# A change to a kernel

A Trainium2 kernel in raw Bass. Each change is traced through the code before it is run; then its result is given, and at the end why.

## The inputs

The reference program's inputs, by name, type and shape:

~~~text
L0_attn_hidden_states: float32 [4, 1024, 256]
L0_attn_Wq: float32 [256, 256]
L0_attn_bq: float32 [256]
L0_attn_Wk: float32 [256, 256]
L0_attn_bk: float32 [256]
L0_attn_Wv: float32 [256, 256]
L0_attn_bv: float32 [256]
L0_attn_Wo: float32 [256, 256]
L0_attn_bo: float32 [256]
L0_attn_emb_rel_k: float32 [1, 9, 16]
L0_attn_emb_rel_v: float32 [1, 9, 16]
L0_ffn_gate_w: float32 [256, 8]
L0_ffn_gate_b: float32 [8]
L0_ffn_w1: float32 [8, 256, 1024]
L0_ffn_w3: float32 [8, 256, 1024]
L0_ffn_w2: float32 [8, 1024, 256]
~~~

## The kernel

This version passes the check below. Parts that the changes do not touch are left out, as marked.

~~~python
import concourse.bass as bass
from concourse import mybir
from contextlib import ExitStack
F32 = mybir.dt.float32
BF16 = mybir.dt.bfloat16
F16 = mybir.dt.float16
ALU = mybir.AluOpType
ACT = mybir.ActivationFunctionType
AX = mybir.AxisListType
P = 128
NB, L, E = 4, 1024, 256
H, D = 16, 16
T = NB * L
NT = T // P
TB = L // P
KC = E // P
CH = 512
NC = T // CH
CT = CH // P
W = 4
NM = 2 * W + 1
HG = 4
NG = NB * H // HG
VW = 32
PARTS = 2
# ... lines 26 to 46 left out
def after(eng, sem, value):
    if not (isinstance(value, int) and value <= 0):
        eng.wait_ge(sem, value)
def scratch(nc):
    def dram(name, shape, dt):
        return nc.dram_tensor(name, shape, dt, kind="Internal").ap()
    return dict(
# ... lines 54 to 57 left out
        vx=dram("vx_rows", [T, H * VW], F32),
        sq=dram("q_parts", [PARTS, NB, H // HG, HG, D, L], F16),
        sk=dram("k_parts", [PARTS, NB, H // HG, HG, D, L], F16),
# ... lines 61 to 63 left out
def norm_and_project(nc, c, dr, x, Wq, bq, Wk, bk, Wv, bv, rel_k, gate_w, gate_b, band, dst, meta, spare, table, iota_e, slot_expert, size, w1, w3, wsum):
    with ExitStack() as ctx:
# ... lines 66 to 86 left out
        xnT = sb("xnT", [P, 2, KC, CH])
        qkT = sb("qkT", [P, 2 * KC, CH])
# ... lines 89 to 97 left out
        part = [sb(f"part{i}", [P, 2 * KC, CH], F16) for i in range(PARTS)]
        vrow = sb("vrow", [P, CT, E])
        vx = sb("vx", [P, CT, H, VW])
        qrow = sb("qrow", [P, CT, E])
        krow = sb("krow", [P, CT, E])
        pT = ps("pT", [P, 2, CH])
        pqk = ps("pqk", [P, 2 * KC, CH])
        pv = ps("pv", [P, 2, CH])
# ... lines 106 to 129 left out
        with nc.Block() as block:
            @block.sync
            def _(sp):
# ... lines 133 to 154 left out
                def put_part(n, b, u, p):
                    sp.wait_ge(part_ok[p], n + 1)
                    for a, parts in enumerate((dr["sq"], dr["sk"])):
                        for k in range(KC):
                            rows = parts[p, b, 2 * k:2 * k + 2, :, :, u * CH:(u + 1) * CH].rearrange("g h d c -> (g h d) c")
                            sp.dma_start(rows, part[p][:, a * KC + k, :]).then_inc(st_part[p], 16)
                def chunk(n, u, b):
# ... lines 162 to 165 left out
                    sp.dma_start(rows_view(dr["vx"])[n], vx[:].rearrange("p i h v -> p i (h v)")).then_inc(st_v, 16)
# ... lines 167 to 182 left out
            def _(pool):
                nc.gpsimd.memset(full[:], 1.0).then_inc(full_ok, 1)
                nc.gpsimd.memset(zpad[:], 0.0).then_inc(const_ok, 1)
                nc.gpsimd.memset(vx[:], 0.0).then_inc(const_ok, 1)
                pool.wait_ge(const_ok, 2)
                nc.gpsimd.memset(vx[:, :, :, D:D + 1], 1.0).then_inc(const_ok, 1)
# ... lines 189 to 201 left out
            def _(dve):
                def normed(n):
# ... lines 204 to 221 left out
                    after(dve, tp_ok, n)
                    after(dve, st_xn, 16 * n)
# ... lines 224 to 227 left out
                def values(n):
                    dve.wait_ge(v_ok, n + 1)
                    after(dve, st_v, 32 * n)
                    for u in range(2):
                        src = pv[:, u, :].rearrange("p (i e) -> p i e", i=2)
                        b = bvb[:].rearrange("p (o e) -> p o e", o=1).broadcast_to([P, 2, E])
                        nc.vector.tensor_tensor(vrow[:, 2 * u:2 * u + 2, :], src, b, ALU.add)
                        for i in range(2):
                            last = nc.vector.tensor_tensor(
                                vx[:, 2 * u + i, :, 0:D], src[:, i, :].rearrange("p (h d) -> p h d", d=D),
                                bvb[:].rearrange("p (h d) -> p h d", d=D), ALU.add)
                    last.then_inc(v_out, 1)
# ... lines 240 to 251 left out
                def chunk(n, u, b):
                    if not isinstance(n, int) or n + 1 < NC:
                        normed(n + 1)
                    values(n)
                    dve.wait_ge(part_ok[0], n + 1)
                    after(dve, st_part[1], 16 * 2 * KC * n)
                    for a in range(2):
                        rows = slice(a * KC, (a + 1) * KC)
                        last = nc.vector.scalar_tensor_tensor(out=part[1][:, rows, :], in0=qkT[:, rows, :], scalar=size[:, a:a + 1],
                                                              in1=part[0][:, rows, :], op0=ALU.mult, op1=ALU.subtract)
# ... lines 262 to 293 left out
            def _(act):
# ... lines 295 to 302 left out
                def chunk(n, u, b):
# ... lines 304 to 308 left out
                    after(act, part_ok[1], n)
# ... lines 310 to 315 left out
                    after(act, st_part[0], 16 * 2 * KC * n)
                    for a in range(2):
                        rows = slice(a * KC, (a + 1) * KC)
                        last = nc.scalar.activation(part[0][:, rows, :], qkT[:, rows, :], ACT.Copy, scale=size[:, a:a + 1])
# ... lines 320 to 323 left out
                    after(act, st_rows, 32 * n)
# ... lines 325 to 333 left out
                def load_weights(n):
                    after(act, wsum_ok, 2 * n)
# ... lines 336 to 357 left out
            def _(pe):
                def columns(n):
                    pe.wait_ge(xn_ok, n + 1)
                    after(pe, xnT_ok, n)
# ... lines 362 to 365 left out
                def chunk(n, u, b):
                    pe.wait_ge(xnT_ok, n + 1)
                    for a in range(2 * KC):
                        m = a % KC
                        if m == 0:
                            after(pe, (qrow_ok, krow_ok)[a // KC], n)
# ... lines 372 to 375 left out
                    after(pe, rel_out, n)
# ... lines 377 to 414 left out
def attention(nc, c, dr, band, bmax, neg, oa, dst, meta, spare):
    XS = 2 * TB * HG
# ... lines 417 to 420 left out
    X1 = TB * HG
    B1, B2, BP = 2, 3, 4
    with ExitStack() as ctx:
# ... lines 424 to 431 left out
        qs = sb("qs", [P, 2, HG, L], F16)
        ks = sb("ks", [P, 2, HG, L], F16)
        lows, highs = slice(0, ROWS), slice(SIDE, STACK + ROWS)
        vx = sb("vx", [P, 2, TB, HG * VW])
        pr = sb("pr", [P, BP, HG, CH])
        mx = sb("mx", [P, HG, TB])
        seen = sb("seen", [P, 2, L], BF16)
        mb = sb("mb", [P, HG, TB])
        mparts = sb("mparts", [P, 4, HG, TB], F16)
        mt = sb("mt", [2 * HG * TB, P], F16)
        ot = sb("ot", [P, CH])
# ... lines 443 to 453 left out
        s2 = ps("s2", [P, B2, CH])
        po = ps("po", [P, CH])
# ... lines 456 to 459 left out
        s2_ok, exp_ok, pv_ok, ot_ok, otT_ok, oa_ok = (
            sem("s2_ok"), sem("exp_ok"), sem("pv_ok"), sem("ot_ok"), sem("otT_ok"), sem("oa_ok"))
# ... lines 462 to 464 left out
        vd = dr["vx"].rearrange("(b i p) (g v) -> b g p i v", p=P, i=TB, v=HG * VW)
        def turn(u, n):
            return (u * XS + n) % B2
        def freed(g, u, n):
            return g * XS + n - 2 + (1 if u == 0 and n < 2 else 0)
        def value_turn(k):
            half, i = k // TB, k % TB
            return half * TB * HG + max(3 * i + 11, HG * (i + 1) + 2)
        def far_pieces(tile, half):
            pieces = []
            for r in range(2):
                first = tile * P + r * SIDE - W
                a, b = max(first, half * CH), min(first + SIDE + 2 * W, half * CH + CH)
                if a < b:
                    pieces.append((r, a - half * CH, b - a, a - (tile * P - W)))
# ... lines 480 to 485 left out
        with nc.Block() as block:
            @block.sync
            def _(sp):
                def load1(g, u):
                    for dst, src, parts in ((qs, sq, Q_PARTS), (ks, sk, K_PARTS)):
                        for j, part in enumerate(parts):
                            sp.dma_start(dst[j * D:(j + 1) * D, u], src[g, part]).then_inc(in1[u], 16)
                def load2(g, b, gg, u):
                    for dst, src, parts in ((qs, sq, Q_PARTS), (ks, sk, K_PARTS)):
                        for j, part in enumerate(parts):
                            sp.dma_start(dst[STACK + j * D:STACK + (j + 1) * D, u], src[g, part]).then_inc(in2[u], 16)
                    sp.dma_start(vx[:, u], vd[b, gg]).then_inc(vin[u], 16)
                def maximum(g, u):
                    sp.wait_ge(mt_ok, g + 1)
                    for j in range(MROWS):
                        sp.dma_start(qs[SIDE + j:SIDE + j + 1, u].rearrange("o h (i t) -> o (h i) t", t=P),
                                     mt[j * HG * TB:(j + 1) * HG * TB, :]).then_inc(m_in, 16)
# ... lines 503 to 513 left out
                def step(g, b2, g2, u, more1=True, more2=True):
# ... lines 515 to 518 left out
                    if more2:
                        sp.wait_ge(pv_ok, 2 * TB * (g + 1))
# ... lines 521 to 542 left out
            def _(pool):
# ... lines 544 to 551 left out
                    if t < TB + 2:
                        pool.wait_ge(win_early[u], 32 * (k + 1))
                    else:
                        pool.wait_ge(win_in[u], 32 * (k + 1 - (TB + 2) // 2))
                    held = kw[:, u, :].rearrange("p (m e) -> p m e", m=NM)
                    nc.gpsimd.tensor_tensor(held, held, qw[:, u:u + 1, :].broadcast_to([P, NM, E]), ALU.mult).then_inc(mul_ok, 1)
                def fold(t, u):
                    terms = kw[:, u, :].rearrange("p (q d) -> p q d", d=D)
                    pool.wait_ge(mul_ok, t + 1)
                    for f in range(FOLDS):
                        w = D >> (f + 1)
                        if f < FOLDS - 1:
                            nc.gpsimd.tensor_tensor(terms[:, :, 0:w], terms[:, :, 0:w], terms[:, :, w:2 * w],
                                                    ALU.add).then_inc(fold_ok, 1)
                            pool.wait_ge(fold_ok, (FOLDS - 1) * (t - TB) + f + 1)
                        else:
                            nc.gpsimd.tensor_tensor(dot[:, u, :].rearrange("p (q o) -> p q o", o=1), terms[:, :, 0:w],
                                                    terms[:, :, w:2 * w], ALU.add).then_inc(sum_ok, 1)
                    pool.wait_ge(sum_ok, t - TB + 1)
                def add_to_band(t, u):
                    scores = band[:, t, :, :].rearrange("p m h -> p (m h)")
                    nc.gpsimd.tensor_tensor(scores, scores, dot[:, u, :], ALU.add).then_inc(band_ok, 1)
                    pool.wait_ge(band_ok, t + 1)
                def load_rows(m):
                    after(pool, sent[m % 2], 2 * CT * 16 * (m // 2))
                    pool.dma_start(xn[:, m % 2, :, 0:E], xn_v[m]).then_inc(xn_in[m % 2], 16)
                    nc.gpsimd.tensor_copy(xn[:, m % 2, :, E:XE], meta[:, m * CT:(m + 1) * CT, :]).then_inc(meta_ok, 1)
                def send(t):
                    m = t // CT
                    if t == 0:
                        pool.wait_ge(zero_out, 16 * N_ZERO)
                    if t % CT == 0:
                        if 1 < m + 1 < NC:
                            load_rows(m + 1)
                        pool.wait_ge(xn_in[m % 2], 16 * (m // 2 + 1))
                        pool.wait_ge(meta_ok, m + 1)
                    for k in range(2):
                        nc.gpsimd.indirect_dma_start(
                            out=dr["xs"], out_offset=bass.IndirectOffsetOnAxis(ap=dst[:, t, k:k + 1], axis=0),
                            in_=xn[:, m % 2, t % CT, :], in_offset=None).then_inc(sent[m % 2], 16)
                load_rows(0)
                load_rows(1)
                products(0, 0, 0)
                for t in range(TB):
                    if t < TB - 1:
                        products(t + 1, (t + 1) % 2, (t + 1) // 2)
                    pool.wait_ge(part_ok, PIECES * (t + 1))
                    add_to_band(t, t % 2)
                for t in range(TB, NT):
                    pool.wait_ge(mparts_ok, (t - TB) // 2 + 1)
                    products(t, t % 2, t // 2)
                    fold(t, t % 2)
                    if t < NT - 2:
                        load_window(pool, t + 2, t % 2, win_in)
                    add_to_band(t, t % 2)
                for t in range(NT):
                    send(t)
                for u in range(2):
                    pool.wait_ge(sent[u], 16 * NT)
            @block.tensor
            def _(pe):
                def pass1(g, u, n):
                    n, half = n // 2, n % 2
                    h, i, buf = n // TB, n % TB, n % B1
                    if half == 0:
                        if n == MT or n == 0 and isinstance(g, int) and g == 1:
                            after(pe, mt_ok, g)
                        after(pe, mx_ok, g * X1 + n - B1 + 1)
                    last = nc.tensor.matmul(s1[:, buf, half * CH:(half + 1) * CH], qs[lows, u, h, i * P:(i + 1) * P],
                                            ks[lows, u, h, half * CH:(half + 1) * CH], start=True, stop=True, tile_position=(0, 0))
                    if half == 1:
                        last.then_inc(s1_ok, 1)
                def pass2(g, u, n):
                    half, i, h, bank = n // (TB * HG), n // HG % TB, n % HG, turn(u, n)
                    after(pe, exp_ok, freed(g, u, n))
                    far = far_pieces(i, half)
                    last = nc.tensor.matmul(s2[:, bank, :], ks[highs, u, h, i * P:(i + 1) * P],
                                            qs[highs, u, h, half * CH:(half + 1) * CH],
                                            start=True, stop=not far, tile_position=(SIDE, 0))
                    for x, (r, a, m, j) in enumerate(far):
# ... lines 632 to 647 stand in the diff
                        last = nc.tensor.transpose(po[:, i * P:(i + 1) * P], ot[:, i * P:(i + 1) * P], c["ident"][:])
                    last.then_inc(otT_ok, 1)
                def maximum_rows(g, ahead=True):
                    pe.wait_ge(mparts_ok, g + 1)
                    if ahead:
                        pe.wait_ge(mx_ok, (g + 1) * X1 + MT - 1)
                    nc.tensor.transpose(s1[:, 0, 0:P // 2].bitcast(F16), mparts[:].rearrange("p j h i -> p (j h i)"),
                                        c["ident16"][:]).then_inc(mt_ps_ok, 1)
                def group(g, u, k, carried=True, groups_behind=2):
                    def first_pass(j):
                        if j < XS:
                            pass1(g + 1, 1 - u, j)
                        elif groups_behind > 1:
                            if j == XS:
                                pe.wait_ge(in1[u], 16 * N_STACK * (k + 1))
                            pass1(g + 2, u, j - XS)
                    pe.wait_ge(in2[u], 16 * N_STACK * k)
                    pe.wait_ge(vin[u], 16 * k)
                    pe.wait_ge(m_in, 16 * MROWS * (g + 1))
                    if not carried:
                        pe.wait_ge(in1[1 - u], 16 * N_STACK * (k + u))
                    done = LEAD if carried else 0
                    for n in range(XS):
                        pass2(g, u, n)
                        if groups_behind:
                            upto = min(LEAD + n + 1, XS + LEAD) if carried else (
                                min(XS, -(-XS * (n + 1) // (XS - LEAD))) + max(0, n + 1 - (XS - LEAD)))
# ... lines 675 to 689 stand in the diff
                pe.wait_ge(in1[0], 16 * N_STACK)
                for n in range(XS):
                    pass1(0, 0, n)
                maximum_rows(0, False)
                group(0, 0, 1, carried=False)
                with pe.Fori(0, NG // 2 - 2) as r:
                    group(2 * r + 1, 1, r + 1)
                    group(2 * r + 2, 0, r + 2)
# ... lines 698 to 704 stand in the diff
                CHAIN = 3
                bmax_v = bmax[:].rearrange("p (b i) (g h) -> p b g h i", i=TB, h=HG)
                neg_v = neg[:].rearrange("p (b i) (g h) -> p b g h i", i=TB, h=HG)
                def channel_sums(t, u, piece):
                    M = NM // PIECES
                    if piece == 0:
                        dve.wait_ge(mul_ok, t + 1)
                        after(dve, band_ok, t - 1)
                    nc.vector.tensor_reduce(
                        dot[:, u, piece * M * H:(piece + 1) * M * H],
                        kw[:, u, piece * M * E:(piece + 1) * M * E].rearrange("p (q d) -> p q d", d=D),
                        AX.X, ALU.add).then_inc(part_ok, 1)
                def band_maximum(t):
                    dve.wait_ge(band_ok, t + 1)
                    nc.vector.tensor_reduce(bmax[:, t, :], band[:, t, :, :].rearrange("p m h -> p h m"),
                                            AX.X, ALU.max).then_inc(bmax_ok, 1)
                def maxima(b, v):
                    def link(ins, k):
                        ins.then_inc(chain, 1)
                        dve.wait_ge(chain, g * CHAIN + k)
                    g, u = NG // NB * b + v, v % 2
                    g0 = g == 0
                    for n in range(X1):
                        h, i, buf = n // TB, n % TB, n % B1
                        if g0 and n % HG > 0:
                            channel_sums(n // HG, n // HG % 2, n % HG - 1)
                        elif g0 and n // HG > 1:
                            band_maximum(n // HG - 2)
                        elif not g0 and n in (X1 // 2, X1 - 4) and TB + 2 * (g - 1) < NT:
                            band_maximum(TB + 2 * (g - 1) + (0 if n == X1 // 2 else 1))
                        dve.wait_ge(s1_ok, g * X1 + n + 1)
                        nc.vector.tensor_tensor_reduce(
                            out=seen[:, buf, :], in0=s1[:, buf, :], in1=c["hide"][:, (TB - 1 - i) * P:(TB - 1 - i) * P + L],
                            scale=1.0, scalar=LOW, op0=ALU.add, op1=ALU.max, accum_out=mx[:, h, i:i + 1]).then_inc(mx_ok, 1)
                    if g0:
                        band_maximum(TB - 2)
                        band_maximum(TB - 1)
                    dve.wait_ge(mx_ok, (g + 1) * X1)
                    dve.wait_ge(bmax_ok, TB * (b + 1))
                    link(nc.vector.scalar_tensor_tensor(out=mb[:], in0=bmax_v[:, b, v], scalar=SPREAD ** 2, in1=mx[:],
                                                        op0=ALU.mult, op1=ALU.max), 1)
                    link(nc.vector.tensor_scalar(mparts[:, 0], mb[:], -1.0 / ONE, None, ALU.mult), 2)
                    link(nc.vector.scalar_tensor_tensor(out=mparts[:, 1], in0=mb[:], scalar=-1.0 / ONE, in1=mparts[:, 0],
                                                        op0=ALU.mult, op1=ALU.subtract), 3)
                    nc.vector.tensor_tensor(neg_v[:, b, v], mparts[:, 0], mparts[:, 1], ALU.add).then_inc(mparts_ok, 1)
                nc.vector.memset(mparts[:], 0.0).then_inc(zeros_ok, 1)
                dve.wait_ge(zeros_ok, 1)
                for b in range(NB):
                    for v in range(NG // NB):
                        maxima(b, v)
                dve.wait_ge(mparts_ok, NG)
                nc.vector.tensor_scalar(neg[:], neg[:], ONE / SPREAD ** 2, None, ALU.mult).then_inc(mparts_ok, 1)
                dve.wait_ge(mparts_ok, NG + 1)
                nc.vector.tensor_tensor(band[:], band[:], neg[:].rearrange("p n (o h) -> p n o h", o=1).broadcast_to(
                    [P, NT, NM, H]), ALU.add)
            @block.scalar
            def _(act):
                def copy_sums(g, half):
                    act.wait_ge(pv_ok, 2 * TB * g + TB * (half + 1))
                    nc.scalar.copy(ot[:], po[:]).then_inc(ot_ok, 1)
                oa_v = oa[:].rearrange("p (b s i) (g h) v -> p b s g i h v", i=CT, s=2, h=HG)
                def keep_rows(b, v, half):
                    act.wait_ge(otT_ok, 2 * (NG // NB * b + v) + half + 1)
                    nc.scalar.copy(oa_v[:, b, half, v],
                                   po[:].rearrange("p (i h v) -> p i h v", h=HG, v=VW)[:, :, :, 0:D + 1]).then_inc(oa_ok, 1)
                def keep_maximum(g):
                    act.wait_ge(mt_ps_ok, g + 1)
                    after(act, m_in, 16 * MROWS * g)
                    nc.scalar.copy(mt[:], s1[0:2 * HG * TB, 0, 0:P // 2].bitcast(F16)).then_inc(mt_ok, 1)
                def exps(b, v, before=None):
                    g, u = NG // NB * b + v, v % 2
                    for n in range(XS):
                        k = n // HG
                        act.wait_ge(s2_ok, g * XS + n + 1)
                        if n % HG == 0:
                            after(act, pv_ok, g * 2 * TB + k - BP + 1)
                        nc.scalar.activation(pr[:, k % BP, n % HG], s2[:, turn(u, n)], ACT.Exp,
                                             scale=SPREAD ** -2).then_inc(exp_ok, 1)
                        if n == 3 and before:
                            copy_sums(g - 1, 1)
                        if n == 8 and before:
                            keep_rows(*before, 1)
                        if n == TB * HG + 3:
                            copy_sums(g, 0)
                        if n == TB * HG + 8:
                            keep_rows(b, v, 0)
                        if n == XS - MLEAD - 1 and not (isinstance(b, int) and g == NG - 1):
                            keep_maximum(g + 1)
                final = NG // NB - 1
# ... lines 794 to 803 left out
                copy_sums(NG - 1, 1)
# ... lines 805 to 933 left out
def finish_and_experts(nc, c, dr, x, Wo, bo, rel_v, band, oa, w1, w3, w2, table, iota_e, slot_expert, wsum):
    with ExitStack() as ctx:
# ... lines 936 to 974 left out
        py = ps("py", [P, ST, CH])
# ... lines 976 to 1038 left out
        with nc.Block() as block:
            @block.sync
            def _(sp):
# ... lines 1042 to 1046 left out
                def load_split(s, m):
                    after(sp, wl_ok, 2 * NPC * s - (NPC if m == 0 else 0))
# ... lines 1049 to 1069 left out
            def _(pool):
# ... lines 1071 to 1084 left out
                def products(t, u, k):
                    pool.wait_ge(v_in[u], 32 * (k + 1))
                    after(pool, res_ok, t - 1)
                    nc.gpsimd.tensor_tensor(xb[:, u, :], xt[:, u, :], bob[:], ALU.add)
                    after(pool, on_ok, t - 1)
# ... lines 1090 to 1118 left out
            def _(pe):
                def columns(s, u, k):
                    pe.wait_ge(x_in[u], 16 * (k + 1))
                    after(pe, xl_ok, s)
# ... lines 1123 to 1126 left out
                def hidden(s, u, f):
                    before = f - PA if f >= PA else max(g for g in range(FC) if g % PA == f % PA) - FC
                    after(pe, h_ok, s * FC + before + 1)
# ... lines 1130 to 1135 left out
                def outputs(s, u, f):
                    pe.wait_ge(h_ok, s * FC + f + 1)
                    if f == 0:
                        after(pe, y_ok, s)
# ... lines 1140 to 1144 left out
                def exp_columns(t, j):
                    pe.wait_ge(e_ok, t + 1)
                    after(pe, ont_ok, t)
                    nc.tensor.transpose(pcol[:, 0, 0:P], e[:, j, 0:P], c["ident"][:])
                    nc.tensor.transpose(pcol[0:R1, 0, P:2 * P], e[:, j, P:P + R1], c["ident"][:]).then_inc(et_ps_ok, 1)
                def relative(t, j):
# ... lines 1151 to 1153 left out
                    after(pe, on_ok, t)
                    after(pe, res_ok, t)
# ... lines 1156 to 1199 left out
            def _(act):
# ... lines 1201 to 1203 left out
                def split_high(s, u, m, piece):
# ... lines 1205 to 1207 left out
                    k, cols = piece // 2, slice(piece % 2 * w, (piece % 2 + 1) * w)
                    nc.scalar.activation(wh[:, u, m, k, cols], ws[:, m, k, cols], ACT.Copy,
                                         scale=up[:, m, bass.ds(s, 1)]).then_inc(wh_ok, 1)
                def keep_outputs(s, u, k):
                    act.wait_ge(y_ps, s + 1)
                    act.wait_ge(gate_ok, s + 1)
                    after(act, y_out[u], 32 * k)
# ... lines 1215 to 1217 left out
                def take_exps(t, u):
                    after(act, on_ok, t - 1)
# ... lines 1220 to 1227 left out
                def slot(s, u, k, tiles=True):
# ... lines 1229 to 1237 left out
                    for f in range(FC):
                        act.wait_ge(a_ok, s * FC + f + 1)
                        after(act, h_ok, s * FC + f - 1)
# ... lines 1241 to 1256 left out
            def _(dve):
# ... lines 1258 to 1269 left out
                def window_sum(t, j, part):
                    dve.wait_ge(prod_ok, t + 1)
                    cols = slice(part * P, (part + 1) * P)
                    link(nc.vector.tensor_reduce(o1[:, cols], prod[:, j, :, cols].rearrange("p m e -> p e m"), AX.X, ALU.add))
                def rows(t, j):
# ... lines 1275 to 1278 left out
                    after(dve, att_ok, t)
# ... lines 1280 to 1282 left out
                    after(dve, on_ps_ok, t - 1)
# ... lines 1284 to 1294 left out
                def split_low(s, u, m, piece):
                    dve.wait_ge(wh_ok, 2 * NPC * s + NPC * m + piece + 1)
                    w = F // 2
                    k, cols = piece // 2, slice(piece % 2 * w, (piece % 2 + 1) * w)
                    nc.vector.scalar_tensor_tensor(out=wl[:, u, m, k, cols], in0=ws[:, m, k, cols], scalar=up[:, m, bass.ds(s, 1)],
                                                   in1=wh[:, u, m, k, cols], op0=ALU.mult, op1=ALU.subtract).then_inc(wl_ok, 1)
                def rows_of(s, u, k):
                    dve.wait_ge(x_in[u], 16 * (k + 1))
                    after(dve, y_out[u], 32 * k)
# ... lines 1304 to 1473 left out
~~~

## The check

Each version is built for the chip and then run in the instruction-level simulator with its race detector on. The run must end, and the outputs must be finite and agree with the reference within bounds. A version can fail by a data race, a semaphore race, a deadlock, NaN or inf, wrong values, a read of memory that it has not written, or a refusal by the build. The simulator fills memory that was never written with NaN and refuses most reads of bytes that still belong to an earlier tile. The race detector takes semaphore waits and drains, with what follows from them, as order. Queue order serves between TensorE's matmuls and transposes, except in the row-tile case below; on another engine it does not order a compute instruction's write after an earlier compute instruction's read, whatever the distance. It also counts as data races, when nothing orders them, two engines on one PSUM bank and 32-partition quadrant, reads included; two matmuls from different row tiles of one tiling mode into one bank and quadrant; and two Pool instructions in which different Q7 cores both read or both write the same 16 partitions, the cores being counted from each operand's start partition. A wait on an engine's compute instruction covers its earlier compute instructions. Most reads of SBUF or PSUM bytes last written under another tensor's name are refused, padding included.

## Change 1, to the kernel above

~~~diff
--- before.py
+++ after.py
@@ -632,16 +632,19 @@
                         last = nc.tensor.matmul(s2[:, bank, a:a + m], c["eye"][SIDE:P, r, :], c["far"][SIDE:P, r, j:j + m],
                                                 start=False, stop=(x == len(far) - 1), tile_position=(SIDE, 0))
                     last.then_inc(s2_ok, 1)
-                def values(g, u, k):
+                def values(g, u, k, part):
                     half, i = k // TB, k % TB
-                    pe.wait_ge(exp_ok, g * XS + HG * (k + 1))
-                    if i == 0:
-                        after(pe, oa_ok, 2 * g + half)
+                    cols = slice(part * (CH // 2), (part + 1) * (CH // 2))
+                    if part == 0:
+                        pe.wait_ge(exp_ok, g * XS + HG * (k + 1))
+                        if i == 0:
+                            after(pe, oa_ok, 2 * g + half)
                     for h in range(HG):
-                        last = nc.tensor.matmul(po[h * VW:(h + 1) * VW, :], vx[:, u, i, h * VW:(h + 1) * VW],
-                                                pr[:, k % BP, h, :], start=(i == 0), stop=(i == TB - 1),
+                        last = nc.tensor.matmul(po[h * VW:(h + 1) * VW, cols], vx[:, u, i, h * VW:(h + 1) * VW],
+                                                pr[:, k % BP, h, cols], start=(i == 0 and part == 0), stop=(i == TB - 1 and part == 1),
                                                 tile_position=(0, h * VW))
-                    last.then_inc(pv_ok, 1)
+                    if part == 1:
+                        last.then_inc(pv_ok, 1)
                 def output_rows(g, half):
                     pe.wait_ge(ot_ok, 2 * g + half + 1)
                     for i in range(CT):
@@ -675,15 +678,17 @@
                             while done < upto:
                                 first_pass(done)
                                 done += 1
-                        if n == 2 and carried:
-                            values(g - 1, 1 - u, 2 * TB - 1)
+                        if n in (2, 3) and carried:
+                            values(g - 1, 1 - u, 2 * TB - 1, n - 2)
                         if n == 7 and carried:
                             output_rows(g - 1, 1)
                         if n == TB * HG + 7:
                             output_rows(g, 0)
                         for kk in range(2 * TB - 1):
                             if n == value_turn(kk):
-                                values(g, u, kk)
+                                values(g, u, kk, 0)
+                            if n == value_turn(kk) + (1 if kk % TB == TB - 1 else 2):
+                                values(g, u, kk, 1)
                         if n == XS - MLEAD and groups_behind:
                             maximum_rows(g + 1, groups_behind > 1)
                 pe.wait_ge(ones_ok, 2)
@@ -698,7 +703,8 @@
                 group(NG - 3, 1, NG // 2 - 1)
                 group(NG - 2, 0, NG // 2, groups_behind=1)
                 group(NG - 1, 1, NG // 2, groups_behind=0)
-                values(NG - 1, 1, 2 * TB - 1)
+                values(NG - 1, 1, 2 * TB - 1, 0)
+                values(NG - 1, 1, 2 * TB - 1, 1)
                 output_rows(NG - 1, 1)
             @block.vector
             def _(dve):
~~~

### Trace

1. The hunks in order.
- `values` gains `part`. Its matmuls now write `po[h*VW:(h+1)*VW, cols]` with `cols` 256 wide and read `pr[:, k % BP, h, cols]`. The start flag needs `part == 0`, the stop flag `part == 1`. The waits on `exp_ok` and `oa_ok` stand under part 0, the increment of `pv_ok` under part 1.
- `group`: the carried call is made at n = 2 (part 0) and n = 3 (part 1). Each `kk` in `range(2 * TB - 1)` issues part 0 at `value_turn(kk)` and part 1 one or two turns later.
- Tail: the last `values` is called twice. The PSUM bank is that of `po`. The semaphores are `exp_ok`, `oa_ok` and `pv_ok`.

2. Accumulation: does part 1 at i = 0, with start False, add onto stale sums? Head h writes partitions 32h to 32h+31, one quadrant. Part 0 at i = 0 has start True. The Trainium skill's PSUM page says that such a matmul clears the bits over the whole 2 KiB bank on the quadrants it writes. `po` is [P, 512] fp32, so columns 256 to 511 come out with clear bits, and part 1 overwrites there. At i = 1 both halves have set bits and add. Part 1 of k precedes part 0 of k+1 in the printed turns, and both are on the tensor queue. The flags hold.

3. Operands: 256 fp32 columns fit one bank. The weights `vx[:, u, i, 32 columns]` and tile position (0, 32h) are unchanged, and the row tile is the full height. `cols` of part 1 starts at byte 1024, aligned. Nothing here is refused.

4. Does part 1 read `pr` before it is written? Part 0 of the same k waits for `exp_ok` at `g * XS + HG * (k + 1)`, and part 1 comes later on that same engine, so the wait stands ahead of it. The slot is reused only after `after(act, pv_ok, g * 2 * TB + k - BP + 1)`, and `pv_ok` rises on the last matmul of part 1. Matmuls complete in program order on TensorE, so both halves are finished by then.

5. The turns by hand. TB = 1024/128 = 8, HG = 4, XS = 2·8·4 = 64, so n runs 0 to 63. `value_turn(k)` is half·32 + max(3i + 11, 4(i+1) + 2).
- Half 0, i = 0 to 7: 11, 14, 17, 20, 23, 26, 30, 34.
- Half 1, i = 0 to 6: 43, 46, 49, 52, 55, 58, 62.
- Part 1 in half 0: 13, 16, 19, 22, 25, 28, 32, and 35 for i = 7 (offset 1).
- Part 1 in half 1: 45, 48, 51, 54, 57, 60, and for k = 14: 62 + 2.

6. Is turn 64 ever reached? The offset line is `value_turn(kk) + (1 if kk % TB == TB - 1 else 2)`. For kk = 14, kk % 8 = 6, so the offset is 2 and the comparison is `n == 64`. The loop is `for n in range(XS)`, whose last n is 63. The carried branch calls only `2 * TB - 1`, that is k = 15, at n = 2 and 3 of the next group. No line issues `values(g, u, 14, 1)`. Two things are lost per group: the right half of block 14's product, and one increment of `pv_ok`.

7. Count in group 0. Part 1 of k = 0 to 13 gives 14 increments. Part 1 of k = 15, in group 1 at n = 3, gives the fifteenth. The former code gave 16 by then. Is there any other producer of `pv_ok` before someone waits for 16? In group 1 the first own `values` with part 1 is at n = 13.

8. The waiter on ScalarE: in `exps` for group 1, after the exp of n = 3, the line `if n == 3 and before: copy_sums(g - 1, 1)` calls `act.wait_ge(pv_ok, 2 * TB * g + TB * (half + 1))` with g = 0, half = 1, which is 16. The call that sets `before` is left out, but group 1 must have its predecessor copied, since `output_rows(0, 1)` waits on `ot_ok` at 2 and only `copy_sums` raises `ot_ok`. Before that, the exp gates of k = 0 in group 1 need `pv_ok` at 13, which 14 meets.

9. TensorE meanwhile: in group 1, `pass2` at n = 7 waits for `exp_ok` at `freed` = 64 + 7 − 2 = 69. ScalarE has done the exps of n = 0 to 3, so `exp_ok` stands at 68 and ScalarE waits inside `copy_sums`. TensorE stops at n = 7. Even past that, `output_rows(0, 1)` at n = 7 waits for `ot_ok` at 2, which the same `copy_sums` raises. The sixteenth increment lies at n = 13. So ScalarE waits for TensorE and TensorE for ScalarE, with no third party that increments `pv_ok`. Sync is held too, by `sp.wait_ge(pv_ok, 2 * TB * (g + 1))` at 16.

10. Could something fail earlier, in group 0? `copy_sums(0, 0)` needs `pv_ok` at 8, reached by part 1 of k = 7 at n = 35; TensorE's `pass2` there needs 33 exps, which are available, and ScalarE copies after the exp of n = 35. `output_rows(0, 0)` at n = 39 writes `po` after `ot_ok` reaches 1. Part 0 of k = 8 at n = 43 waits for `oa_ok` at 1, so `po` is read out before start clears it.

11. The `pr` gates in group 0: k = 4 (n = 16) needs one `pv_ok`, which comes at n = 13; k = 10 (n = 40) needs 7, at n = 32; k = 15 (n = 60) needs 12, at n = 54. None of them blocks. No new pair on the `po` bank is left unordered: ScalarE's reads of `po` come after a full count and before `oa_ok` or `ot_ok` lets TensorE write.

12. Weighing. The missing part 1 of k = 14 would also leave the right half of the sums wrong, but no output is reached. The lost increment is certain on every schedule: the count stays at 15 where 16 is waited for, and the only later increments lie behind that wait. No race stands ahead of it in the printed lines. The forecast is that the run stops in group 1 with ScalarE in `copy_sums(0, 1)` and TensorE in `pass2` at n = 7: a deadlock.

Verdict before the run: it deadlocks (chance of passing: 2 in 100).

### Result

The version deadlocked.

~~~text
DeadlockException: Deadlock detected!
simulate(): machine quiescent with 26 timeline(s) still parked — deadlock:
  core 0 I-2535: parked on SemWait { wait: SyncWait { sync_type: semaphore, id: 179, ant_name: Some("t_pv_ok"), wait_mode: sem_ge_imm, wait_value: Some(16), wait_reg: None }, receive_overhead_ns: 0 }
  core 0 I-3350: parked on SemWait { wait: SyncWait { sync_type: semaphore, id: 173, ant_name: Some("t_mparts_ok"), wait_mode: sem_ge_imm, wait_value: Some(3), wait_reg: None }, receive_overhead_ns: 8 }
  core 0 I-4636: parked on SemWait { wait: SyncWait { sync_type: semaphore, id: 178, ant_name: Some("t_exp_ok"), wait_mode: sem_ge_reg, wait_value: None, wait_reg: Some("PE_tmp_4633") }, receive_overhead_ns: 29 }
[cut]
~~~

## Trying a fix

Step 6 found this fault: part 1 of block 14 is due at turn 64, beyond the last turn, 63. The message fits steps 7 and 8, with `t_pv_ok` awaited at 16 and only 15 increments possible. The repair can issue that part inside its group; capping the turn at `XS - 1` does so.

~~~diff
--- before.py
+++ after.py
@@ -688,5 +688,5 @@
                             if n == value_turn(kk):
                                 values(g, u, kk, 0)
-                            if n == value_turn(kk) + (1 if kk % TB == TB - 1 else 2):
+                            if n == min(value_turn(kk) + (1 if kk % TB == TB - 1 else 2), XS - 1):
                                 values(g, u, kk, 1)
                         if n == XS - MLEAD and groups_behind:
~~~

Only block 14 reaches the cap: part 0 stays at turn 62 and part 1 moves to turn 63, ahead of block 15 at turns 2 and 3 of the next group. Each group then raises `pv_ok` 16 times. The `pr` gate for k = 2 of the next group needs 15, which turn 63 supplies before turn 8. The remaining risk is the split accumulation in `po`, never yet run to the end; it looks sound by the bank-wide clear. Chance of passing: 91 in 100.

The patched version passed the check.

The run confirms that the split version ends with correct outputs in the simulator; the patched version was not run on a chip. It does not test the cap apart from the rest of change 1. The patch cures the fault and gives up only block 14's two-turn gap, now one turn. The forecast's "turns 2 and 3 of the next group" is false for the last group, whose block 15 is issued in the tail.

## Why change 1 failed

The deciding rule is in the code: an increment that no turn issues never arrives, and here it leaves together with half a product. Before the change one call per block carried both, and the latest turn, `value_turn(14)` = 62, lay inside `range(XS)`. A chip would hang too; the Trainium skill's page on debugging hangs lists unsatisfiable semaphore waits as a cause. No chip run is shown.

The trace in hindsight. Step 6 decided it, by testing turn 64 against `range(XS)`; steps 7 to 9 turned the lost increment into the wait for 16 and the circle.

Step 8 inferred that `before` is set in group 1, since that call is left out; the message's wait for 16 agrees, though it does not tell ScalarE from Sync. Step 2's sentence that part 1 of k precedes part 0 of k+1 is false for k = 14 in the failing version, where that part 1 is never issued. The other loss that step 6 named, the right half of block 14, has the same cause, and the patched version issues it at turn 63. That version's pass also agrees with the simulator on the flags in step 2, but settles nothing about the chip.

To carry over. When one call is split into two turns of a loop, compute the turn of the second part for every block, the last ones above all, and compare it with the loop's last index. Where that part carries a semaphore increment, recount the increments against the waits that follow.
